# A change to a kernel

A Trainium2 kernel in raw Bass. Each change is traced through the code before it is run; then its result is given, and at the end why.

## The kernel

This version passes the check below. Parts that the changes do not touch are left out, as marked.

~~~python
import concourse.bass as bass
from concourse import mybir
from contextlib import ExitStack
def build_program(nc, x, src, dst, etype, eweight, conv_w, conv_b, lin_w, lin_b, bases, w_comp, out):
    fp32, bf16 = mybir.dt.float32, mybir.dt.bfloat16
    i32, u32 = mybir.dt.int32, mybir.dt.uint32
    ALU = mybir.AluOpType
    ACT = mybir.ActivationFunctionType
    AX = mybir.AxisListType
    ds = bass.ds
    P = 128
    N, D = x.shape
    E = src.shape[0]
    LAYERS = conv_w.shape[0]
    RELS, NB = w_comp.shape
    BLK = 125
    NBLK = N // BLK
    ROWL = E // BLK
    TILES = -(-E // P)
    TPB = 33
    NCHK = -(-TILES // TPB)
    LTILES = TILES - TPB * (NCHK - 1)
    LNODES = N - P * (NCHK - 1)
    PADN = 4095
    assert N == NBLK * BLK and E == ROWL * BLK and 0 < LNODES <= P
    BW = 5
    QW = BW * NBLK
    WIN = 256
    WUSE = WIN - 1
    UB = 5
    NBUK = UB * P
    SSTEP = 165
    NSMP = E // SSTEP // BLK
    GRP = 4
    GN = GRP * BW
    NGRP = -(-(N // BW) // GRP)
    CH = 480
    GPC = CH // GN
    NCH = -(-N // CH)
    LASTG = NGRP - GPC * (NCH - 1)
    CW = [CH] * (NCH - 1) + [N - CH * (NCH - 1)]
    SW = [CH] * (NCH - 1) + [LASTG * GN]
    COFF = [CH * NBLK * c for c in range(NCH)]
    ADJ = COFF[-1] + NBLK * SW[-1]
    UBT = 4
    NUB = -(-NBLK // UBT)
    WN = 48
    WBACK = 21
    LO = [P * j // TPB - WBACK for j in range(TPB)]
    MAGIC = 12582912.0
    EPS = 1e-5
    BIG = 6 * P
    TAILR = TILES - BIG
    LEFT = E - (TILES - 1) * P
    ctx = ExitStack()
    with ctx:
        def sb(name, shape, dt):
            return ctx.enter_context(nc.sbuf_tensor(name, shape, dt))
        def sem(name):
            return ctx.enter_context(nc.semaphore(name))
        arena = sb("arena", [P, ADJ], bf16)
# ... lines 62 to 81 left out
        def carve(byte, cols, dt, size):
            return arena[:, byte // 2:(byte + cols * size) // 2].bitcast(dt)
# ... lines 84 to 89 left out
        EW = UB * WIN
# ... lines 91 to 96 left out
        RAW = 7 * P
# ... lines 98 to 108 left out
        SLOTS = 4
# ... lines 110 to 116 left out
        OHC = 2 * P * GRP * 2
# ... lines 118 to 122 left out
        RB = CH * NBLK * 2
        h_old = [carve(RB * l, N, fp32, 4) for l in range(LAYERS)]
        basesS = carve(12544, NB * D, fp32, 4).rearrange("p (b d) -> p b d", b=NB)
        srcI = carve(14592, TILES, u32, 4)
        dl = carve(17920, TILES, fp32, 4)
# ... lines 128 to 130 left out
        coef = carve(2 * RB + 12800, TILES * NB, fp32, 4).rearrange("p (t b) -> p t b", b=NB)
# ... lines 132 to 135 left out
        aggf = carve(4 * RB + 16896, NB * P, fp32, 4).rearrange("p (b n) -> p b n", b=NB)
        bnst = carve(4 * RB + 18944, UBT * 8, fp32, 4).rearrange("p (t s) -> p t s", t=UBT)
        mv = carve(4 * RB + 19072, NBLK * 2, fp32, 4).rearrange("p (t s) -> p t s", s=2)
        rstd = carve(4 * RB + 19328, NBLK, fp32, 4)
        iota_w = carve(4 * RB + 19456, WN, fp32, 4)
        shift = carve(4 * RB + 20224, NBLK, fp32, 4)
        iota_wf = carve(4 * RB + 19712, P, fp32, 4)
        ystage = carve(4 * RB + 20480, 2 * D, fp32, 4).rearrange("p (s d) -> p s d", s=2)
        fst = carve(4 * RB + 21504, 16, fp32, 4)
        idxg = carve(4 * RB + 21632, TPB, u32, 4)
        x1r = carve(2 * RB, NCHK * D, fp32, 4).rearrange("p (s d) -> p s d", s=NCHK)
        gat = carve(5 * RB, TPB * D, fp32, 4).rearrange("p (j d) -> p j d", j=TPB)
        MS = 3
        mov = carve(5 * RB + 17408, MS * NB * WN, fp32, 4).rearrange("p (s b w) -> p s b w", s=MS, b=NB)
        zeros = arena[:, (5 * RB + 20480) // 2:(5 * RB + 20480) // 2 + 512]
        H4 = 12544
        g_h = [carve(H4 * l, N, fp32, 4) for l in range(LAYERS)]
        g_hs = carve(H4 * 3, N, fp32, 4)
        g_iota = carve(H4 * 4, N, fp32, 4)
        g_hot = carve(H4 * 5, N, fp32, 4)
        G0 = H4 * 6
        g_dst, g_src, g_w, g_ty = [carve(G0 + 3328 * a, TILES, dt, 4) for a, dt in enumerate((fp32, u32, fp32, fp32))]
        g_relw = carve(G0 + 4 * 3328, TILES, fp32, 4)
        g_coef = carve(G0 + 5 * 3328, TILES * NB, fp32, 4).rearrange("p (t b) -> p t b", b=NB)
        g_xb = carve(G0 + 33280, NBLK * D, fp32, 4).rearrange("p (s d) -> p s d", s=NBLK)
        g_tab = carve(G0 + 46080, NBLK * D, fp32, 4).rearrange("p (s d) -> p s d", s=NBLK)
        g_rows = carve(G0 + 58880, D, fp32, 4)
# ... lines 163 to 170 left out
        table_d = nc.dram_tensor("table_scratch", [N, D], fp32, kind="Internal").ap()
        dinv_d = nc.dram_tensor("dinv_scratch", [NBUK * BW], fp32, kind="Internal").ap()
        edge_d = [nc.dram_tensor(f"edge_scratch{a}", [P, TILES], dt, kind="Internal").ap()
                  for a, dt in enumerate((fp32, u32, fp32, fp32, fp32))]
        h_d = [nc.dram_tensor(f"h_scratch{l}", [P, N], fp32, kind="Internal").ap() for l in range(LAYERS)]
        x1_d = nc.dram_tensor("x1_scratch", [N, D], fp32, kind="Internal").ap()
        ps = ctx.enter_context(nc.psum_tensor("ps", [P, 8, 512], fp32))
# ... lines 178 to 212 left out
        s_agg = sem("aggregated")
        s_rd = sem("aggregate_read")
        s_exp = sem("exp_ready")
        s_h = sem("h_ready")
        s_hs = sem("h_stored")
        s_back = [sem(f"reloaded{r}") for r in range(6)]
        s_xb = sem("x_plus_bias")
        s_lin = sem("lin_ready")
        s_var = sem("variance_ready")
        s_std = sem("std_ready")
        s_shift = sem("shift_ready")
        s_x1 = sem("x1_ready")
        s_x1d = sem("x1_stored")
        s_x1r = sem("x1_rows_loaded")
        s_iw = sem("places_in_psum")
        s_pad = sem("edge_tail_padded")
        s_idx = sem("indices_ready")
        s_g = [sem(f"gathered{g}") for g in range(3)]
        s_m = sem("moving_ready")
        s_mu = sem("tile_done")
        s_zero = sem("zeros_made")
        s_fold = sem("chunk_folded")
        s_af = sem("chunk_sum_ready")
        s_fin = sem("chunk_transformed")
        s_fv = sem("chunk_variance")
        s_fs = sem("chunk_std")
        s_y = sem("chunk_normalised")
        s_out = sem("chunk_stored")
        s_flag = sem("flag_ready")
        s_vch = sem("dve_chain")
        s_ach = sem("act_chain")
        s_pch = sem("pool_chain")
# ... lines 245 to 257 left out
        e_exp = sem("g_exp_ready")
        e_h = sem("g_h_ready")
        e_lin = sem("g_product_ready")
        e_lc = sem("g_product_taken")
        e_var = sem("g_variance_ready")
        e_std = sem("g_std_ready")
        e_x1 = sem("g_x1_ready")
        e_x1d = sem("g_x1_stored")
        e_agg = sem("g_aggregate_copied")
        e_y = sem("g_result_ready")
        e_out = sem("g_result_stored")
        e_nop = sem("g_wait_taken")
        GG = TPB // 3
        NJ = 2 + 8 + NCH + 6
        def cover(j):
            need = min(N, (j + 1) * UBT * BLK)
            return -(-need // CH)
        def blocks_of(j):
            return range(UBT * j, min(NBLK, UBT * (j + 1)))
        def agg_bank(l, c):
            return c % 3 if l == 0 else c % 5
        block = ctx.enter_context(nc.Block())
        GC = UBT * BLK
        GW = [min(N, GC * (c + 1)) - GC * c for c in range(NUB)]
        PASSES = 1 + LAYERS + NB
        def general_sp(sp):
            sp.wait_ge(s_x1d, 16 * NUB)
            sp.wait_ge(s_zero, 3)
            sp.dma_start(hT[:, :], h_d[0]).then_inc(e_ld, 16)
            for t, a in ((g_dst, 4), (g_src, 1), (g_w, 3), (g_ty, 2)):
                sp.dma_start(t[:, :], edge_d[a]).then_inc(e_ld, 16)
            sp.dma_start(g_bases[:, :, :], bases.rearrange("b i o -> i b o")).then_inc(e_ld, 16)
            sp.dma_start(g_linb[:, :], lin_b.rearrange("(o d) -> o d", o=1).broadcast_to([P, D])).then_inc(e_ld, 16)
            sp.dma_start(g_xb[0:BLK], x.rearrange("(s p) d -> p s d", p=BLK)).then_inc(e_ld, 16)
            for l in range(LAYERS):
# ... lines 293 to 298 left out
            sp.wait_ge(e_out, 16)
        def general_pool(pool):
            pool.wait_ge(s_x1d, 16 * NUB)
            nc.gpsimd.iota(g_iota[:, :], pattern=[[1, N]], base=0, channel_multiplier=0, allow_small_or_imprecise_dtypes=True).then_inc(e_io, 1)
            nc.gpsimd.memset(g_rows[:, :], 1.0).then_inc(e_io, 1)
            nc.gpsimd.memset(g_zero[:, :], 0.0).then_inc(e_io, 1)
            nc.gpsimd.memset(g_nop[:, :], 0.0).then_inc(e_nop, 1)
            for p in range(1, PASSES):
                table = table_d if p <= LAYERS else x1_d
                if p <= LAYERS:
                    pool.wait_ge(e_td, 16 * p)
                else:
                    pool.wait_ge(e_x1d, 16)
                with pool.Fori(0, TILES) as t:
                    pool.wait_ge(e_idx, t + (TILES * (p - 1) + 1))
                    pool.wait_ge(e_nop, t + (TILES * (p - 1) + 1))
                    nc.gpsimd.tensor_tensor(g_nop[:, 0:1], epst[:, 0:1], epst[:, 0:1], ALU.add).then_inc(e_nop, 1)
                    nc.gpsimd.indirect_dma_start(out=g_rows[:, :], out_offset=None, in_=table,
                                                 in_offset=bass.IndirectOffsetOnAxis(ap=g_idx1[:, 0:1], axis=0)).then_inc(e_ga[p - 1], 16)
        def general_act(act):
            act.wait_ge(e_mm, TILES + 1)
            for c in range(NUB):
                ins = nc.scalar.activation(dinv_all[:, GC * c:GC * c + GW[c]], ps[:, c, 0:GW[c]], ACT.Sqrt, bias=onesf[:, 0:1])
                ins.then_inc(e_sq, 1)
            for l in range(LAYERS):
                for c in range(NUB):
                    act.wait_ge(e_min, NUB * l + c + 1)
                    nc.scalar.activation(work[:, 1, 0:GW[c]], work[:, 1, 0:GW[c]], ACT.Exp).then_inc(e_exp, 1)
            for r in range(2):
                act.wait_ge(e_var, r + 1)
                nc.scalar.activation(g_std[0:BLK, 0:NBLK], g_mv[0:BLK, :, 1], ACT.Sqrt, bias=epst[0:BLK, 0:1]).then_inc(e_std, 1)
        def general_dve(dve, link):
            V = nc.vector
# ... lines 332 to 341 left out
            def onehots(p):
                with dve.Fori(0, TILES) as t:
                    dve.wait_ge(e_mm, t + ((TILES + 1) * p + 1))
                    if p > 0:
                        V.tensor_copy(g_idx1[:, 0:1], g_src[:, ds(t, 1)]).then_inc(e_idx, 1)
                    if p <= LAYERS:
                        V.tensor_scalar(g_hot[:, :], g_iota[:, :], g_dst[:, ds(t, 1)], None, ALU.is_equal).then_inc(e_hot, 1)
                    else:
                        co = g_coef[:, ds(t, 1), p - 1 - LAYERS]
                        V.tensor_scalar(g_hot[:, :], g_iota[:, :], g_dst[:, ds(t, 1)], co, ALU.is_equal, ALU.mult).then_inc(e_hot, 1)
                dve.wait_ge(e_mm, (TILES + 1) * (p + 1))
# ... lines 353 to 378 left out
            def take(n, j, into):
                b0, nb = blocks_of(j)[0], len(blocks_of(j))
                dve.wait_ge(e_lin, NUB * n + j + 1)
                o = into[0:BLK, b0:b0 + nb, :]
                V.tensor_tensor(o, ps[0:BLK, 7, 0:nb * D].rearrange("p (s d) -> p s d", d=D), o, ALU.add).then_inc(e_lc, 1)
            def norm(r, v):
                for s in range(NBLK):
                    link(V.bn_stats(g_bn[0:BLK, 0:6], v[0:BLK, s, :]))
                    ins = V.bn_aggr(g_mv[0:BLK, s, :], g_bn[0:BLK, 0:6])
                    ins.then_inc(e_var, 1) if s == NBLK - 1 else link(ins)
                dve.wait_ge(e_std, r + 1)
                link(V.reciprocal(g_std[0:BLK, 0:NBLK], g_std[0:BLK, 0:NBLK]))
                for s in range(NBLK):
                    ins = V.tensor_scalar(v[0:BLK, s, :], v[0:BLK, s, :], g_mv[0:BLK, s, 0:1], g_std[0:BLK, s:s + 1], ALU.subtract, ALU.mult)
                    ins.then_inc((e_x1, e_y)[r], 1) if s == NBLK - 1 else link(ins)
# ... lines 394 to 409 left out
        def general_pe(pe):
            T = nc.tensor
            pe.wait_ge(e_io, 3)
            pe.wait_ge(e_ld, 16 * 8)
            def tiles(p):
                with pe.Fori(0, TILES) as t:
                    if p > 0:
                        pe.wait_ge(e_ga[p - 1], t * 16 + 16)
                    pe.wait_ge(e_hot, t + (TILES * p + 1))
                    for c in range(NUB):
                        last = T.matmul(ps[:, c, 0:GW[c]], g_rows[:, :], g_hot[:, GC * c:GC * c + GW[c]],
                                        start=False, stop=False, skip_group_check=True)
                    last.then_inc(e_mm, 1)
            def clear():
                for c in range(NUB):
                    last = T.matmul(ps[:, c, 0:GW[c]], g_zero[:, :], g_iota[:, 0:GW[c]],
                                    start=True, stop=False, skip_group_check=True)
                last.then_inc(e_mm, 1)
# ... lines 428 to 466 left out
        def _(sp):
# ... lines 468 to 495 left out
            sp.dma_start(srcI[:, :], edge_d[1]).then_inc(s_back[0], 16)
            sp.dma_start(dl[:, :], edge_d[0]).then_inc(s_back[0], 16)
            sp.dma_start(basesS[:, :, :], bases.rearrange("b i o -> i b o")).then_inc(s_back[0], 16)
            sp.dma_start(wE[:, :], edge_d[3]).then_inc(s_back[1], 16)
            sp.dma_start(tyE[:, :], edge_d[2]).then_inc(s_back[1], 16)
            sp.dma_start(linbB[:, :], lin_b.rearrange("(o d) -> o d", o=1).broadcast_to([P, D])).then_inc(s_back[1], 16)
            for l in range(1, LAYERS):
                sp.wait_ge(s_h, NCH * l)
# ... lines 504 to 510 left out
            FULL = P * (NCHK - 1)
# ... lines 512 to 514 left out
            with sp.If(covered == 1):
                sp.wait_ge(s_x1d, 16 * NUB)
                sp.dma_start(x1r[:, 0:NCHK - 1, :], x1_d[0:FULL, :].rearrange("(s p) d -> p s d", p=P)).then_inc(s_x1r, 16)
                sp.dma_start(x1r[0:LNODES, NCHK - 1, :], x1_d[FULL:N, :]).then_inc(s_x1r, 16)
                with sp.Fori(0, NCHK - 1) as c:
                    sp.wait_ge(s_y, c + 1)
                    sp.dma_start(out_v[ds(c, 1), :, :].rearrange("s p d -> (s p) d"), ystage[:, 0, :]).then_inc(s_out, 16)
                sp.wait_ge(s_y, NCHK)
                sp.dma_start(out[FULL:N, :], ystage[0:LNODES, 0, :]).then_inc(s_out, 16)
                sp.wait_ge(s_out, 16 * NCHK)
            with sp.Else():
                general_sp(sp)
        @block.gpsimd
        def _(pool):
            for a in range(4):
                nc.gpsimd.memset(raws[a][:, 6, :], PADN if a == 0 else 0).then_inc(s_pad, 1)
            nc.gpsimd.iota(thr[:, :], pattern=[[BW, NBUK]], base=0, channel_multiplier=0, allow_small_or_imprecise_dtypes=True).then_inc(s_iota, 1)
            nc.gpsimd.iota(thr_g[:, :], pattern=[[BW * P, UB]], base=0, channel_multiplier=BW, allow_small_or_imprecise_dtypes=True).then_inc(s_iota, 1)
            nc.gpsimd.iota(iota_f[:, :], pattern=[[1, P]], base=0, channel_multiplier=-1, allow_small_or_imprecise_dtypes=True).then_inc(s_iota, 1)
            nc.gpsimd.iota(iota_v[:, :, :], pattern=[[1, P], [0, 2]], base=0, channel_multiplier=0, allow_small_or_imprecise_dtypes=True).then_inc(s_iota, 1)
            nc.gpsimd.iota(baseT[:, :], pattern=[[P, TILES]], base=0, channel_multiplier=0, allow_small_or_imprecise_dtypes=True).then_inc(s_iota, 1)
            nc.gpsimd.memset(ones[:, :], 1.0).then_inc(s_const, 1)
            nc.gpsimd.memset(onesf[:, :], 1.0).then_inc(s_const, 1)
# ... lines 538 to 541 left out
            edges_of = [a.rearrange("(n o) -> n o", o=1) for a in (dst, src)]
            pool.wait_ge(s_idxs, 1)
            for b in range(UB):
                nc.gpsimd.indirect_dma_start(out=swin[:, b, :], out_offset=None, in_=edges_of[0],
                                             in_offset=bass.IndirectOffsetOnAxis(ap=idx_s[:, b:b + 1], axis=0)).then_inc(s_swin, 16)
            pool.wait_ge(s_idxw, 1)
            for b in range(UB):
                for a, win in enumerate((dwin, ewin)):
                    nc.gpsimd.indirect_dma_start(out=win[:, b, 0:WUSE], out_offset=None, in_=edges_of[a],
                                                 in_offset=bass.IndirectOffsetOnAxis(ap=idx_w[:, b:b + 1], axis=0)).then_inc(s_bwin, 16)
            for t in range(NUB + 1):
                if t < NUB:
                    b0, nb = blocks_of(t)[0], len(blocks_of(t))
                    pool.wait_ge(s_hi, t + 1)
                    wk = work[0:BLK, t % 3, 0:nb * D].rearrange("p (s d) -> p s d", d=D)
                    nc.gpsimd.tensor_tensor(wk, wk, u[0:BLK, b0:b0 + nb, 0, :], ALU.subtract).then_inc(s_r1, 1)
                if t >= 1:
                    b0, nb = blocks_of(t - 1)[0], len(blocks_of(t - 1))
                    pool.wait_ge(s_mid, t)
                    wk = work[0:BLK, (t - 1) % 3, 0:nb * D].rearrange("p (s d) -> p s d", d=D)
                    nc.gpsimd.tensor_tensor(u[0:BLK, b0:b0 + nb, 2, :], wk, u[0:BLK, b0:b0 + nb, 1, :], ALU.subtract).then_inc(s_u, 1)
            pool.wait_ge(s_agg, NCH * (LAYERS - 1) + 5)
            nc.gpsimd.iota(iota_w[:, :], pattern=[[1, WN]], base=0, channel_multiplier=0, allow_small_or_imprecise_dtypes=True).then_inc(s_zero, 1)
            nc.gpsimd.memset(carry[:, :], 0.0).then_inc(s_zero, 1)
            pool.wait_ge(s_agg, NCH * (LAYERS - 1) + 6)
            nc.gpsimd.memset(zeros[:, :], 0.0).then_inc(s_zero, 1)
            pool.wait_ge(s_flag, 1)
            covered = pool.value_load(flag[0:1, 0:1], min_val=0, max_val=1)
            with pool.If(covered == 1):
                def gathers(c, first, count=TPB):
                    for g in range(-(-count // GG)):
                        pool.wait_ge(s_idx, 3 * c + g + 1)
                        if not first:
                            pool.wait_ge(s_mu, TPB * c - TPB + GG * (g + 1))
                        pool.wait_ge(s_x1d, 16 * NUB)
                        if not first or g:
                            pool.wait_ge(s_pch, c * 3 + g)
                        nc.gpsimd.tensor_tensor(fst[:, 12:13], epst[:, 0:1], epst[:, 0:1], ALU.add).then_inc(s_pch, 1)
                        for j in range(GG * g, min(count, GG * (g + 1))):
                            nc.gpsimd.indirect_dma_start(out=gat[:, j, :], out_offset=None, in_=x1_d,
                                                         in_offset=bass.IndirectOffsetOnAxis(ap=idxg[:, j:j + 1], axis=0)).then_inc(s_g[g], 16)
                gathers(0, True)
                with pool.Fori(1, NCHK - 1) as c:
                    gathers(c, False)
                gathers(NCHK - 1, False, count=LTILES)
            with pool.Else():
                general_pool(pool)
        @block.scalar
        def _(act):
            for a in range(3):
                act.wait_ge(s_raw[a], 48)
                nc.scalar.copy(rawf[a][:, 0:6, :], raws[a][:, 0:6, :]).then_inc(s_rawf, 1)
                nc.scalar.copy(rawf[a][0:TAILR, 6, :], raws[a][0:TAILR, 6, :]).then_inc(s_rawf, 1)
            n = 0
            def take(dest, rows, cols):
                nonlocal n
                act.wait_ge(s_job, n + 1)
                nc.scalar.copy(dest, ps[0:rows, n % 7, 0:cols]).then_inc(s_ev, 1)
                n += 1
            take(wT[:, :, :].rearrange("p l d -> p (l d)"), P, LAYERS * D)
# ... lines 602 to 626 left out
            def write_block(c, i, slot):
                region = adj[:, COFF[c]:COFF[c] + NBLK * SW[c]].rearrange("p (s n) -> p s n", s=NBLK)
                k = GPC * c + 2 * i + slot
                act.wait_ge(s_blk, k + 1)
                at = i * (2 * GN) + slot * GN
                nc.scalar.copy(region[:, :, at:at + GN], ps[:, 3 + k % SLOTS, 0:GN * NBLK].rearrange("p (n s) -> p s n", s=NBLK), saturate=False).then_inc(s_ach, 1)
                counts = ps[:, 3 + k % SLOTS, 0:GN * NBLK]
                nc.scalar.activation(above[k % SLOTS], counts, ACT.Relu, bias=minus7[:, 0:1], accum_out=over[:, k:k + 1]).then_inc(s_adj, 1)
            def parts(l, t):
                if t < NUB:
                    b0, nb = blocks_of(t)[0], len(blocks_of(t))
                    act.wait_ge(s_uf, NUB * l + t + 1)
                    nc.scalar.copy(u[0:BLK, b0:b0 + nb, 0, :], work[0:BLK, t % 3, 0:nb * D].rearrange("p (s d) -> p s d", d=D)).then_inc(s_hi, 1)
                if 0 < t <= NUB:
                    b0, nb = blocks_of(t - 1)[0], len(blocks_of(t - 1))
                    act.wait_ge(s_r1, NUB * l + t)
                    nc.scalar.copy(u[0:BLK, b0:b0 + nb, 1, :], work[0:BLK, (t - 1) % 3, 0:nb * D].rearrange("p (s d) -> p s d", d=D)).then_inc(s_mid, 1)
            def exps(l, c):
                act.wait_ge(s_rd, 2 * NCH * l + 2 * c + 2)
                nc.scalar.activation(work[:, 1, 0:CW[c]], work[:, 1, 0:CW[c]], ACT.Exp).then_inc(s_exp, 1)
# ... lines 647 to 667 left out
            for j in range(NUB + 1):
                if j < NUB:
                    b0, nb = blocks_of(j)[0], len(blocks_of(j))
                    act.wait_ge(s_var, j + 1)
                    nc.scalar.activation(rstd[0:BLK, b0:b0 + nb], mv[0:BLK, b0:b0 + nb, 1], ACT.Sqrt, bias=epst[0:BLK, 0:1]).then_inc(s_std, 1)
                if j > 0:
                    b0, nb = blocks_of(j - 1)[0], len(blocks_of(j - 1))
                    act.wait_ge(s_shift, j)
                    for q in range(b0, b0 + nb):
                        ins = nc.scalar.activation(xb[0:BLK, q, :], xb[0:BLK, q, :], ACT.Identity, bias=shift[0:BLK, q:q + 1], scale=rstd[0:BLK, q:q + 1])
                        ins.then_inc(s_x1, 1) if q == b0 + nb - 1 else ins.then_inc(s_ach, 1)
            act.wait_ge(s_flag, 1)
            covered = act.value_load(flag[0:1, 0:1], min_val=0, max_val=1)
            with act.If(covered == 1):
                act.wait_ge(s_zero, 3)
                nc.scalar.copy(ps[:, 4, 0:WN], iota_w[:, :]).then_inc(s_iw, 1)
                with act.Fori(0, NCHK) as c:
                    act.wait_ge(s_fv, c + 1)
                    nc.scalar.activation(fst[:, 8:9], fst[:, 7:8], ACT.Sqrt, bias=epst[:, 0:1]).then_inc(s_fs, 1)
            with act.Else():
                general_act(act)
        @block.vector
        def _(dve):
            chain = [0]
            def link(ins):
                chain[0] = chain[0] + 1
                ins.then_inc(s_vch, 1)
                dve.wait_ge(s_vch, chain[0])
            def rolled(lo, hi, links, body):
                start = chain[0]
                with dve.Fori(lo, hi) as i:
                    chain[0] = (i - lo) * links + start
                    body(i)
                chain[0] = start + links * (hi - lo)
            V = nc.vector
# ... lines 703 to 707 left out
            for k in range(NSMP):
                V.tensor_scalar(cmp[0:BLK, k, :], thr[0:BLK, :], samp[0:BLK, k:k + 1], None, ALU.is_gt).then_inc(s_cmp, 1)
            dve.wait_ge(s_cnt, 1)
            link(V.tensor_scalar(pos[:, 0, :], ps[:, 7, 0:UB], float(SSTEP), float(-SSTEP), ALU.mult, ALU.add))
# ... lines 712 to 735 left out
            link(V.tensor_scalar(hif[:, :, :], hif[:, :, :], MAGIC, None, ALU.subtract))
            V.scalar_tensor_tensor(swf[:, :, :], hif[:, :, :], float(-BLK), swf[:, :, :], ALU.mult, ALU.add).then_inc(s_win, 1)
            for b in range(UB):
                link(V.tensor_scalar(dwf[:, b, :], dwf[:, b, :], thr_g[:, b:b + 1], None, ALU.subtract))
            link(V.memset(dwf[:, :, WUSE:WIN], -1.0))
            V.scalar_tensor_tensor(hif[:, :, :], dwf[:, :, :], float(NBLK), hif[:, :, :], ALU.mult, ALU.add).then_inc(s_win, 1)
            for b in range(UB):
                for k in range(BW):
# ... lines 744 to 753 left out
            BANK0 = [0, 1, 2, 7, 0, 1, 2]
            def onehots(k, pair, first, groups=2):
                if not first:
                    dve.wait_ge(s_blk, k - (SLOTS - 2))
                for a in range(2):
                    w = (P, QW)[a]
                    codes = sT[a][:, ds(k * 8, 8 * groups)].rearrange("p (j t) -> p j t", t=2)
                    V.tensor_tensor(hot[pair][a][:, 0:GRP * groups, 0:w, :], iota_v[:, None, 0:w, :].broadcast_to([P, GRP * groups, w, 2]),
                                    codes[:, :, None, :].broadcast_to([P, GRP * groups, w, 2]), ALU.is_equal).then_inc(s_hot, 1)
            def scaled(l, t):
                b0, nb = blocks_of(t)[0], len(blocks_of(t))
                dve.wait_ge(s_w, NUB * l + t + 1)
                if t >= 3:
                    dve.wait_ge(s_u, NUB * l + t - 2)
                bank = BANK0[t] if l == 0 else 5 + t % 3
                wk = work[0:BLK, t % 3, 0:nb * D].rearrange("p (s d) -> p s d", d=D)
                V.tensor_tensor(wk, ps[0:BLK, bank, 0:nb * D].rearrange("p (s d) -> p s d", d=D),
                                dinv_col[0:BLK, b0:b0 + nb, None].broadcast_to([BLK, nb, D]), ALU.mult).then_inc(s_uf, 1)
# ... lines 772 to 803 left out
            def relation(r):
                link(V.scalar_tensor_tensor(relw[:, :], tyE[:, :], float(r), wE[:, :], ALU.is_equal, ALU.mult))
                for b in range(NB):
                    s = compB[:, r * NB + b:r * NB + b + 1]
                    if r == 0:
                        link(V.tensor_scalar(coef[:, :, b], relw[:, :], s, None, ALU.mult))
                    else:
                        link(V.scalar_tensor_tensor(coef[:, :, b], relw[:, :], s, coef[:, :, b], ALU.mult, ALU.add))
# ... lines 812 to 837 left out
            for c in range(NCH):
                post(1, c)
                if c == 0:
                    V.tensor_scalar(totals[:, 2:3], excess[:, :], 0.0, float(E) / P, ALU.is_equal, ALU.mult).then_inc(s_tot, 1)
                elif c <= RELS // 2:
                    relation(c - 1)
            L = LAYERS - 1
# ... lines 845 to 859 left out
            for t in range(NUB + 1):
                if t < NUB:
# ... lines 862 to 867 left out
                    for q in range(nb):
                        ins = V.bn_aggr(mv[0:BLK, b0 + q, :], bnst[0:BLK, q, 0:6])
                        ins.then_inc(s_var, 1) if q == nb - 1 else link(ins)
                    dve.wait_ge(s_var, t + 1)
                if t > 0:
                    b0, nb = blocks_of(t - 1)[0], len(blocks_of(t - 1))
                    dve.wait_ge(s_std, t)
                    link(V.reciprocal(rstd[0:BLK, b0:b0 + nb], rstd[0:BLK, b0:b0 + nb]))
                    V.scalar_tensor_tensor(shift[0:BLK, b0:b0 + nb], mv[0:BLK, b0:b0 + nb, 0], -1.0, rstd[0:BLK, b0:b0 + nb],
                                           ALU.mult, ALU.mult).then_inc(s_shift, 1)
            dve.wait_ge(s_x1, NUB)
            dve.wait_ge(s_back[0], 48)
            before = chain[0]
            dve.wait_ge(s_flag, 1)
            covered = dve.value_load(flag[0:1, 0:1], min_val=0, max_val=1)
            with dve.If(covered == 1):
                def indices(c, g, count=TPB):
                    w = min(count, GG * (g + 1)) - GG * g
                    V.tensor_copy(idxg[:, GG * g:GG * g + w], srcI[:, ds(c * TPB + GG * g, w)]).then_inc(s_idx, 1)
                for g in range(3):
                    indices(0, g)
                dve.wait_ge(s_iw, 1)
                dve.wait_ge(s_x1r, 32)
                def moving(c, j, first):
                    if not first:
                        dve.wait_ge(s_mu, c * TPB + (j - MS + 1))
                    V.scalar_tensor_tensor(mov[:, j % MS, :, :], ps[:, 4:5, 0:WN].broadcast_to([P, NB, WN]),
                                           dl[:, ds(c * TPB + j, 1)],
                                           coef[:, ds(c * TPB + j, 1), :].rearrange("p t b -> p (t b)")[:, :, None].broadcast_to([P, NB, WN]),
                                           ALU.is_equal, ALU.mult).then_inc(s_m, 1)
                def fold(c, count=TPB):
                    dve.wait_ge(s_mu, c * TPB + count)
                    link(V.tensor_tensor(acc[:, :], ps[:, 0, 0:NB * P], carry[:, :], ALU.add))
                    V.tensor_copy(carry[:, :], ps[:, 1, 0:NB * P]).then_inc(s_fold, 1)
                    dve.wait_ge(s_fold, c + 1)
                def stats(c):
                    dve.wait_ge(s_fin, c + 1)
                    yv = ystage[:, 1, :]
                    link(V.tensor_tensor(yv, ps[:, 3, 0:D], x1r[:, ds(c, 1), :].rearrange("p s d -> p (s d)"), ALU.add))
                    link(V.bn_stats(fst[:, 0:6], yv))
                    V.memset(fst[:, 10:11], 0.0)
                    V.bn_aggr(fst[:, 6:8], fst[:, 0:6]).then_inc(s_fv, 1)
                def norm(c, first):
                    dve.wait_ge(s_fs, c + 1)
                    link(V.reciprocal(fst[:, 9:10], fst[:, 8:9]))
                    if not first:
                        dve.wait_ge(s_out, c * 16)
                    V.tensor_scalar(ystage[:, 0, :], ystage[:, 1, :], fst[:, 6:7], fst[:, 9:10], ALU.subtract, ALU.mult).then_inc(s_y, 1)
                    dve.wait_ge(s_y, c + 1)
                def chunk(c, head, second=False, count=TPB, following=TPB):
                    at_stats, at_norm = (17, 21) if count == TPB else (11, 13)
                    for j in range(count):
                        moving(c, j, head and j < MS)
                        if j == 1 and not head:
                            fold(c - 1)
                        if j == 8 and not head:
                            dve.wait_ge(s_mu, c * TPB + 6)
                            V.tensor_tensor(aggf[:, :, :].rearrange("p b n -> p (b n)"), ps[:, 2, 0:NB * P], acc[:, :], ALU.add).then_inc(s_af, 1)
                        if j == at_stats and not head:
                            stats(c - 1)
                        if j == at_norm and not head:
                            norm(c - 1, second)
                        for g in range(-(-following // GG)):
                            if j == min(GG * g + 5, TPB - 1):
                                dve.wait_ge(s_g[g], 16 * GG * (c + 1))
                                indices(c + 1, g, following)
                chunk(0, True)
                chunk(1, False, second=True)
                rolled(2, NCHK - 2, 4, lambda c: chunk(c, False))
                chunk(NCHK - 2, False, following=LTILES)
                chunk(NCHK - 1, False, count=LTILES, following=0)
                fold(NCHK - 1, LTILES)
                V.tensor_copy(aggf[:, :, :].rearrange("p b n -> p (b n)"), acc[:, :]).then_inc(s_af, 1)
                stats(NCHK - 1)
                norm(NCHK - 1, False)
            with dve.Else():
                chain[0] = before
                general_dve(dve, link)
        @block.tensor
        def _(pe):
            T = nc.tensor
            pe.wait_ge(s_const, 6)
            pe.wait_ge(s_cmp, NSMP)
            for b in range(UB):
                for k in range(NSMP):
                    last = T.matmul(ps[:, 7, b:b + 1], cmp[0:BLK, k, P * b:P * (b + 1)], ones[0:BLK, 0:1], start=(k == 0), stop=(k == NSMP - 1))
            last.then_inc(s_cnt, 1)
            n = 0
            def job(parts):
                nonlocal n
                if n >= 7:
                    pe.wait_ge(s_ev, n - 6)
                for o0, o1, src_ap, rows in parts:
                    last = T.transpose(ps[0:src_ap.shape[1], n % 7, o0:o1], src_ap, ident[0:rows, 0:rows])
                last.then_inc(s_job, 1)
                n += 1
            pe.wait_ge(s_wl, 64)
# ... lines 965 to 985 left out
            def products(l, j):
                bank = BANK0[j] if l == 0 else 5 + j % 3
                for q, s in enumerate(blocks_of(j)):
                    last = T.matmul(ps[0:BLK, bank, D * q:D * (q + 1)], hT[:, BLK * s:BLK * (s + 1)],
                                    wT[:, l, :], start=True, stop=True)
                last.then_inc(s_w, 1)
            def build(k, slot, first, c=None, q0=0, count=0):
                pe.wait_ge(s_hot, k // 2 * 2 + 2)
                if not first:
                    pe.wait_ge(s_adj, k - (SLOTS - 1))
                done = 0
                for at in range(2 * GRP):
# ... lines 998 to 1000 left out
                    if at == 2 * GRP - 1:
                        last.then_inc(s_blk, 1)
                    while done < count * (at + 1) // (2 * GRP):
                        one_row(0, c, q0 + done // 3, done % 3, first=(q0 == 0))
                        done += 1
            def one_row(l, c, s, k, first=False, end=False):
                region = adj[0:BLK, COFF[c]:COFF[c] + NBLK * SW[c]].rearrange("p (s n) -> p s n", s=NBLK)
                return T.matmul(ps[:, agg_bank(l, c), 0:CW[c]], u[0:BLK, s, k, :], region[:, s, 0:CW[c]],
                                start=(first and s == 0 and k == 0), stop=(end and k == 2))
            def rows(l, c, s, first=False, end=False):
                for k in range(3):
                    last = one_row(l, c, s, k, first, end)
                return last
            def own_loops(l, c):
                lo, end = CH * c, CH * c + CW[c]
                while lo < end:
                    s = lo // BLK
                    hi = min(end, BLK * (s + 1))
                    for k in range(3):
                        T.matmul(ps[:, agg_bank(l, c), lo - CH * c:hi - CH * c], u[0:BLK, s, k, :], identb[0:BLK, lo - BLK * s:hi - BLK * s],
                                 start=False, stop=False)
                    lo = hi
# ... lines 1023 to 1030 left out
            for c in range(1, NCH):
# ... lines 1032 to 1047 left out
                own_loops(0, c - 1)
                rows(0, c - 1, NBLK - 1, end=True).then_inc(s_agg, 1)
            pe.wait_ge(s_adj, NGRP)
            pe.wait_ge(s_rd, 2 * (NCH - 1 - 3) + 1)
            for s in range(NBLK - 1):
                rows(0, NCH - 1, s, first=(s == 0))
            own_loops(0, NCH - 1)
            rows(0, NCH - 1, NBLK - 1, end=True).then_inc(s_agg, 1)
            for l in range(1, LAYERS):
                for j in range(NUB):
# ... lines 1058 to 1061 left out
                for c in range(NCH):
                    if c >= 5:
                        pe.wait_ge(s_rd, 2 * NCH * l + 2 * (c - 5) + 1)
                    if l == LAYERS - 1 and c == 1:
                        pe.wait_ge(s_tot, 3)
                        pe.wait_ge(s_dl, 1)
                        T.matmul(ps[0:1, 7, 0:3], onesf[:, 0:1], totals[:, 0:3], start=True, stop=True).then_inc(s_totp, 1)
                    for s in range(NBLK - 1):
                        if c == 0 and s % UBT == 0:
# ... lines 1071 to 1074 left out
                    own_loops(l, c)
                    rows(l, c, NBLK - 1, end=True).then_inc(s_agg, 1)
            pe.wait_ge(s_flag, 1)
            pe.wait_ge(s_hs, 16 * LAYERS + 16)
            pe.wait_ge(s_back[0], 48)
            for j in range(NUB):
                pe.wait_ge(s_h, NCH * (LAYERS - 1) + cover(j))
                if j >= 3:
                    pe.wait_ge(s_var, j - 2)
                for q, s in enumerate(blocks_of(j)):
                    for k in range(LAYERS + 1):
                        hk = h_old[k] if k < LAYERS else hT
                        last = T.matmul(ps[0:BLK, 5 + j % 3, D * q:D * (q + 1)], hk[:, BLK * s:BLK * (s + 1)], linT[:, k, :],
                                        start=(k == 0), stop=(k == LAYERS))
                last.then_inc(s_lin, 1)
            pe.wait_ge(s_flag, 1)
            covered = pe.value_load(flag[0:1, 0:1], min_val=0, max_val=1)
            with pe.If(covered == 1):
                pe.wait_ge(s_zero, 3)
                pe.wait_ge(s_x1, NUB)
                NPREV = sum(1 for j in range(TPB) if LO[j] < 0)
                def tile(c, j, count):
                    if j % GG == 0:
                        pe.wait_ge(s_g[j // GG], c * (16 * GG) + 16 * min(GG, count - j))
                    pe.wait_ge(s_m, c * TPB + (j + 1))
                    cuts = [(2, LO[j], min(0, LO[j] + WN)), (0, max(0, LO[j]), min(P, LO[j] + WN)), (1, max(P, LO[j]), LO[j] + WN)]
                    off = {0: 0, 1: -P, 2: P}
                    for bank, a, b in cuts:
                        if a >= b:
                            continue
                        o = ps[:, bank, 0:NB * P].rearrange("p (b n) -> p b n", b=NB)[:, :, a + off[bank]:b + off[bank]]
                        last = T.matmul(o, gat[:, j, :], mov[:, j % MS, :, a - LO[j]:b - LO[j]], start=False, stop=False, skip_group_check=True)
                    last.then_inc(s_mu, 1)
                def finish(c):
                    pe.wait_ge(s_af, c + 1)
                    for b in range(NB):
                        last = T.matmul(ps[:, 3, 0:D], aggf[:, b, :], basesS[:, b, :], start=(b == 0), stop=(b == NB - 1))
                    last.then_inc(s_fin, 1)
                def chunk(c, head, count=TPB):
                    if not head:
                        pe.wait_ge(s_fold, c)
                    for bank in (2, 0, 1):
                        T.matmul(ps[:, bank, 0:NB * P], zeros[:, 0:P], zeros[:, 0:NB * P], start=True, stop=False, skip_group_check=True)
                    for j in range(count):
                        tile(c, j, count)
                        if j == min(12, count - 5) and not head:
                            finish(c - 1)
                chunk(0, True)
                with pe.Fori(1, NCHK - 1) as c:
                    chunk(c, False)
                chunk(NCHK - 1, False, LTILES)
                finish(NCHK - 1)
            with pe.Else():
                general_pe(pe)
_INS = ['x', 'src', 'dst', 'edge_type_8', 'edge_weight', 'L0_gnn_conv_w', 'L0_gnn_conv_b', 'L0_gnn_lin_w',
        'L0_gnn_lin_b', 'L1_gnn_bases', 'L1_gnn_w_comp']
_OUTS = [((3125, 128), 'float32')]
def kernel(**inputs):
# ... lines 1133 to 1138 left out
    for name in _INS:
        a = _np.ascontiguousarray(inputs[name])
        arrays[f"in_{name}_dram"] = a
        args.append(nc.dram_tensor(f"in_{name}_dram", a.shape, _mybir.dt.from_np(a.dtype), kind="ExternalInput").ap())
    for i, (shape, dtype) in enumerate(_OUTS):
        dt = _mybir.dt.from_np(_np.dtype(dtype))
        args.append(nc.dram_tensor(f"out_{i}_dram", shape, dt, kind="ExternalOutput").ap())
# ... lines 1146 to 1150 left out
~~~

## The check

Each version is built for the chip and then run in the instruction-level simulator with its race detector on. The run must end, and the outputs must be finite and agree with the reference within bounds. A version can fail by a data race, a semaphore race, a deadlock, NaN or inf, wrong values, a read of memory that it has not written, or a refusal by the build. The simulator fills memory that was never written with NaN and refuses most reads of bytes that still belong to an earlier tile. The race detector takes semaphore waits and drains, with what follows from them, as order. Queue order serves between TensorE's matmuls and transposes, except in the row-tile case below; on another engine it does not order a compute instruction's write after an earlier compute instruction's read, whatever the distance. It also counts as data races, when nothing orders them, two engines on one PSUM bank and 32-partition quadrant, reads included; two matmuls from different row tiles of one tiling mode into one bank and quadrant; and two Pool instructions in which different Q7 cores both read or both write the same 16 partitions, the cores being counted from each operand's start partition. A wait on an engine's compute instruction covers its earlier compute instructions. Most reads of SBUF or PSUM bytes last written under another tensor's name are refused, padding included.

## Change 1, to the kernel above

~~~diff
--- before.py
+++ after.py
@@ -18,6 +18,9 @@
     ROWL = E // BLK
     TILES = -(-E // P)
     TPB = 33
+    BT = 3
+    TB = TPB // BT
+    GB = [0, 12, 24, TPB]
     NCHK = -(-TILES // TPB)
     LTILES = TILES - TPB * (NCHK - 1)
     LNODES = N - P * (NCHK - 1)
@@ -145,9 +148,10 @@
         idxg = carve(4 * RB + 21632, TPB, u32, 4)
         x1r = carve(2 * RB, NCHK * D, fp32, 4).rearrange("p (s d) -> p s d", s=NCHK)
         gat = carve(5 * RB, TPB * D, fp32, 4).rearrange("p (j d) -> p j d", j=TPB)
-        MS = 3
-        mov = carve(5 * RB + 17408, MS * NB * WN, fp32, 4).rearrange("p (s b w) -> p s b w", s=MS, b=NB)
-        zeros = arena[:, (5 * RB + 20480) // 2:(5 * RB + 20480) // 2 + 512]
+        MS = 4
+        mov = carve(5 * RB + 21504, MS * BT * NB * WN, fp32, 4).rearrange("p (s i b w) -> p s i b w", s=MS, i=BT, b=NB)
+        places = arena[:, (5 * RB + 17408) // 2:(5 * RB + 17408) // 2 + TPB * WN // 2 * 2].rearrange("p (j w) -> p j w", w=WN)
+        zeros = arena[:, (5 * RB + 30720) // 2:(5 * RB + 30720) // 2 + 512]
         H4 = 12544
         g_h = [carve(H4 * l, N, fp32, 4) for l in range(LAYERS)]
         g_hs = carve(H4 * 3, N, fp32, 4)
@@ -224,12 +228,12 @@
         s_x1 = sem("x1_ready")
         s_x1d = sem("x1_stored")
         s_x1r = sem("x1_rows_loaded")
-        s_iw = sem("places_in_psum")
         s_pad = sem("edge_tail_padded")
         s_idx = sem("indices_ready")
-        s_g = [sem(f"gathered{g}") for g in range(3)]
+        s_g = [sem(f"gathered{q}") for q in range(TB)]
+        s_oh = sem("places_ready")
         s_m = sem("moving_ready")
-        s_mu = sem("tile_done")
+        s_mu = sem("tiles_done")
         s_zero = sem("zeros_made")
         s_fold = sem("chunk_folded")
         s_af = sem("chunk_sum_ready")
@@ -267,7 +271,6 @@
         e_y = sem("g_result_ready")
         e_out = sem("g_result_stored")
         e_nop = sem("g_wait_taken")
-        GG = TPB // 3
         NJ = 2 + 8 + NCH + 6
         def cover(j):
             need = min(N, (j + 1) * UBT * BLK)
@@ -569,17 +572,15 @@
             covered = pool.value_load(flag[0:1, 0:1], min_val=0, max_val=1)
             with pool.If(covered == 1):
                 def gathers(c, first, count=TPB):
-                    for g in range(-(-count // GG)):
+                    for g in range(sum(1 for a in GB if a < count)):
                         pool.wait_ge(s_idx, 3 * c + g + 1)
-                        if not first:
-                            pool.wait_ge(s_mu, TPB * c - TPB + GG * (g + 1))
                         pool.wait_ge(s_x1d, 16 * NUB)
                         if not first or g:
                             pool.wait_ge(s_pch, c * 3 + g)
                         nc.gpsimd.tensor_tensor(fst[:, 12:13], epst[:, 0:1], epst[:, 0:1], ALU.add).then_inc(s_pch, 1)
-                        for j in range(GG * g, min(count, GG * (g + 1))):
+                        for j in range(GB[g], min(count, GB[g + 1])):
                             nc.gpsimd.indirect_dma_start(out=gat[:, j, :], out_offset=None, in_=x1_d,
-                                                         in_offset=bass.IndirectOffsetOnAxis(ap=idxg[:, j:j + 1], axis=0)).then_inc(s_g[g], 16)
+                                                         in_offset=bass.IndirectOffsetOnAxis(ap=idxg[:, j:j + 1], axis=0)).then_inc(s_g[j // BT], 16)
                 gathers(0, True)
                 with pool.Fori(1, NCHK - 1) as c:
                     gathers(c, False)
@@ -680,7 +681,6 @@
             covered = act.value_load(flag[0:1, 0:1], min_val=0, max_val=1)
             with act.If(covered == 1):
                 act.wait_ge(s_zero, 3)
-                nc.scalar.copy(ps[:, 4, 0:WN], iota_w[:, :]).then_inc(s_iw, 1)
                 with act.Fori(0, NCHK) as c:
                     act.wait_ge(s_fv, c + 1)
                     nc.scalar.activation(fst[:, 8:9], fst[:, 7:8], ACT.Sqrt, bias=epst[:, 0:1]).then_inc(s_fs, 1)
@@ -882,21 +882,30 @@
             covered = dve.value_load(flag[0:1, 0:1], min_val=0, max_val=1)
             with dve.If(covered == 1):
                 def indices(c, g, count=TPB):
-                    w = min(count, GG * (g + 1)) - GG * g
-                    V.tensor_copy(idxg[:, GG * g:GG * g + w], srcI[:, ds(c * TPB + GG * g, w)]).then_inc(s_idx, 1)
+                    a, w = GB[g], min(count, GB[g + 1]) - GB[g]
+                    if w > 0:
+                        V.tensor_copy(idxg[:, a:a + w], srcI[:, ds(c * TPB + a, w)]).then_inc(s_idx, 1)
+                def spots(c, g, count=TPB):
+                    a, w = GB[g], min(count, GB[g + 1]) - GB[g]
+                    if w > 0:
+                        V.tensor_tensor(places[:, a:a + w, :], iota_w[:, None, :].broadcast_to([P, w, WN]),
+                                        dl[:, ds(c * TPB + a, w)][:, :, None].broadcast_to([P, w, WN]), ALU.is_equal).then_inc(s_oh, 1)
                 for g in range(3):
                     indices(0, g)
-                dve.wait_ge(s_iw, 1)
+                dve.wait_ge(s_zero, 3)
+                spots(0, 0)
                 dve.wait_ge(s_x1r, 32)
-                def moving(c, j, first):
-                    if not first:
-                        dve.wait_ge(s_mu, c * TPB + (j - MS + 1))
-                    V.scalar_tensor_tensor(mov[:, j % MS, :, :], ps[:, 4:5, 0:WN].broadcast_to([P, NB, WN]),
-                                           dl[:, ds(c * TPB + j, 1)],
-                                           coef[:, ds(c * TPB + j, 1), :].rearrange("p t b -> p (t b)")[:, :, None].broadcast_to([P, NB, WN]),
-                                           ALU.is_equal, ALU.mult).then_inc(s_m, 1)
-                def fold(c, count=TPB):
-                    dve.wait_ge(s_mu, c * TPB + count)
+                def moving(c, q, head, n=BT):
+                    if BT * q in GB:
+                        dve.wait_ge(s_oh, 3 * c + (GB.index(BT * q) + 1))
+                    if q >= MS:
+                        dve.wait_ge(s_mu, c * TB + (q - MS + 1))
+                    elif not head and q < TB % MS:
+                        dve.wait_ge(s_mu, c * TB - (TB % MS - 1 - q))
+                    V.tensor_tensor(mov[:, q % MS, 0:n, :, :], places[:, BT * q:BT * q + n, None, :].broadcast_to([P, n, NB, WN]),
+                                    coef[:, ds(c * TPB + BT * q, n), :][:, :, :, None].broadcast_to([P, n, NB, WN]), ALU.mult).then_inc(s_m, 1)
+                def fold(c, batches=TB):
+                    dve.wait_ge(s_mu, c * TB + batches)
                     link(V.tensor_tensor(acc[:, :], ps[:, 0, 0:NB * P], carry[:, :], ALU.add))
                     V.tensor_copy(carry[:, :], ps[:, 1, 0:NB * P]).then_inc(s_fold, 1)
                     dve.wait_ge(s_fold, c + 1)
@@ -915,28 +924,33 @@
                     V.tensor_scalar(ystage[:, 0, :], ystage[:, 1, :], fst[:, 6:7], fst[:, 9:10], ALU.subtract, ALU.mult).then_inc(s_y, 1)
                     dve.wait_ge(s_y, c + 1)
                 def chunk(c, head, second=False, count=TPB, following=TPB):
-                    at_stats, at_norm = (17, 21) if count == TPB else (11, 13)
-                    for j in range(count):
-                        moving(c, j, head and j < MS)
-                        if j == 1 and not head:
+                    at_stats, at_norm = (6, 7) if count == TPB else (4, 4)
+                    for q in range(-(-count // BT)):
+                        moving(c, q, head, min(BT, count - BT * q))
+                        if q == 1 and not head:
                             fold(c - 1)
-                        if j == 8 and not head:
-                            dve.wait_ge(s_mu, c * TPB + 6)
+                            indices(c, 2, count)
+                        if q == 0 and not head:
+                            indices(c, 1, count)
+                        if q in (2, 6):
+                            spots(c, (q + 2) // 4, count)
+                        if q == 9:
+                            spots(c + 1, 0, following)
+                        if q == 3 and not head:
+                            dve.wait_ge(s_mu, c * TB + 2)
                             V.tensor_tensor(aggf[:, :, :].rearrange("p b n -> p (b n)"), ps[:, 2, 0:NB * P], acc[:, :], ALU.add).then_inc(s_af, 1)
-                        if j == at_stats and not head:
+                        if q == at_stats and not head:
                             stats(c - 1)
-                        if j == at_norm and not head:
+                        if q == at_norm and not head:
                             norm(c - 1, second)
-                        for g in range(-(-following // GG)):
-                            if j == min(GG * g + 5, TPB - 1):
-                                dve.wait_ge(s_g[g], 16 * GG * (c + 1))
-                                indices(c + 1, g, following)
+                        if q == 7:
+                            indices(c + 1, 0, following)
                 chunk(0, True)
                 chunk(1, False, second=True)
                 rolled(2, NCHK - 2, 4, lambda c: chunk(c, False))
                 chunk(NCHK - 2, False, following=LTILES)
                 chunk(NCHK - 1, False, count=LTILES, following=0)
-                fold(NCHK - 1, LTILES)
+                fold(NCHK - 1, -(-LTILES // BT))
                 V.tensor_copy(aggf[:, :, :].rearrange("p b n -> p (b n)"), acc[:, :]).then_inc(s_af, 1)
                 stats(NCHK - 1)
                 norm(NCHK - 1, False)
@@ -1092,19 +1106,20 @@
             with pe.If(covered == 1):
                 pe.wait_ge(s_zero, 3)
                 pe.wait_ge(s_x1, NUB)
-                NPREV = sum(1 for j in range(TPB) if LO[j] < 0)
                 def tile(c, j, count):
-                    if j % GG == 0:
-                        pe.wait_ge(s_g[j // GG], c * (16 * GG) + 16 * min(GG, count - j))
-                    pe.wait_ge(s_m, c * TPB + (j + 1))
+                    q = j // BT
+                    if j % BT == 0:
+                        pe.wait_ge(s_g[q], c * (16 * BT) + 16 * min(BT, count - j))
+                        pe.wait_ge(s_m, c * TB + (q + 1))
                     cuts = [(2, LO[j], min(0, LO[j] + WN)), (0, max(0, LO[j]), min(P, LO[j] + WN)), (1, max(P, LO[j]), LO[j] + WN)]
                     off = {0: 0, 1: -P, 2: P}
                     for bank, a, b in cuts:
                         if a >= b:
                             continue
                         o = ps[:, bank, 0:NB * P].rearrange("p (b n) -> p b n", b=NB)[:, :, a + off[bank]:b + off[bank]]
-                        last = T.matmul(o, gat[:, j, :], mov[:, j % MS, :, a - LO[j]:b - LO[j]], start=False, stop=False, skip_group_check=True)
-                    last.then_inc(s_mu, 1)
+                        last = T.matmul(o, gat[:, j, :], mov[:, q % MS, j % BT, :, a - LO[j]:b - LO[j]], start=False, stop=False, skip_group_check=True)
+                    if j % BT == BT - 1 or j == count - 1:
+                        last.then_inc(s_mu, 1)
                 def finish(c):
                     pe.wait_ge(s_af, c + 1)
                     for b in range(NB):
@@ -1117,7 +1132,7 @@
                         T.matmul(ps[:, bank, 0:NB * P], zeros[:, 0:P], zeros[:, 0:NB * P], start=True, stop=False, skip_group_check=True)
                     for j in range(count):
                         tile(c, j, count)
-                        if j == min(12, count - 5) and not head:
+                        if j == min(14, count - 3) and not head:
                             finish(c - 1)
                 chunk(0, True)
                 with pe.Fori(1, NCHK - 1) as c:
~~~

### Trace

1. The hunks, in order.
 - Constants: adds `BT = 3`, `TB = 11`, `GB = [0, 12, 24, 33]`.
 - Carves: `MS` becomes 4, `mov` moves and grows, `places` (bf16) is new, and `zeros` moves from `5 * RB + 20480` to `5 * RB + 30720`.
 - Semaphores: `s_iw` goes, `s_g` has 11 members, `s_oh` is new, and `s_mu` counts batches. `GG` goes.
 - Pool gathers: groups follow `GB`, the `s_mu` wait is removed, and increments go to `s_g[j // BT]`.
 - ScalarE: the PSUM bank 4 copy of `iota_w` goes.
 - DVE: `indices`, new `spots`, `moving` per batch, `fold` and the schedule in `chunk`.
 - PE: `tile` waits per batch, and `finish` moves to `min(14, count - 3)`.

2. Sizes. N = 3125 from `_OUTS`, so NBLK = 25, NCH = 7, and CW is six times 480 then 245. The assert gives NCHK = 25 and LNODES = 53, so TILES lies in 793..825. E is not printed. A value of 103125 satisfies the divisions by 125 and by SSTEP (625 samples, NSMP 5) and gives TILES = 806, LTILES = 14. That matches the old last-chunk position 13. `basesS` spans 12544 to 14592, so NB = 4. RB = 480 * 25 * 2 = 24000 bytes. NGRP = 157, LASTG = 13, and the last SW is 260. ADJ = 72000 + 6500 = 78500 elements, or 157000 bytes.

3. Do the new carves overlap one another or leave the arena? `gat` takes 16896 bytes from 120000. `places` is 33 * 48 * 2 = 3168 bytes at 137408, ending at 140576. `mov` is 4 * 3 * 4 * 48 * 4 = 9216 bytes at 141504, ending at 150720. `zeros` is 1024 bytes at 150720, ending at 151744, below 157000. They are disjoint and in bounds.

4. What else lives in those bytes? The arena is also the adjacency `adj`, as `COFF` and `RB` show: chunk c starts at byte 24000 * c. Chunk 5 is 120000..144000 and chunk 6 is 144000..157000. The old `zeros` ended at 141504, inside chunk 5. The new `zeros` and the top of `mov` are inside chunk 6. Who holds each write back until PE has finished with chunk 6?

5. `mov` first. Its writer is DVE's `moving`, after `dve.wait_ge(s_x1, NUB)`. `s_x1` depends on the linear products, which wait `s_h` up to `NCH * (LAYERS - 1) + cover(j)`, with cover(6) = 7. PE issues them after its last `rows(...).then_inc(s_agg, 1)`. All chunk 6 reads are therefore over, and `mov` is closed. `places` is in chunk 5 and its writer `spots` has the same wait ahead of it, so it is closed too.

6. `zeros` next. The writer is on Pool: `pool.wait_ge(s_agg, NCH * (LAYERS - 1) + 6)`, then `nc.gpsimd.memset(zeros[:, :], 0.0)`. No hunk touches this wait. In the last layer PE increments `s_agg` once per chunk, at the end of each c. The value 7 * (LAYERS - 1) + 6 is reached when c = 5 ends. PE then starts c = 6, whose reads are `region[:, s, 0:245]` with row pitch 260.

7. Are the reads really on those bytes? `zeros` starts 6720 bytes into chunk 6, at element 3360, and ends before element 3872. Block s = 12 holds 3120..3379, and columns 240..244 are elements 3360..3364, which are read. Block s = 13 reads 3380..3624 and s = 14 reads 3640..3884. All three meet the memset, on partitions 0..124. The reads are the moving operand of `one_row`, three matmuls per block.

8. Could another wait hold Pool back? Its preceding waits are `s_agg` at +5 and the s_u work before it. Its `s_flag` wait comes after the memset. Nothing between the +6 wait and the memset depends on c = 6. On PE, the wait at c = 6 is `s_rd` at 2 * NCH * l + 3, about chunk 1's read and not about Pool. PE's wait on `s_zero` comes only in the final branch. The pair has no order in either direction: the memset may begin as c = 5 finishes while PE streams c = 6. The left-out wait in PE's inner loop is guarded by c == 0 and s % UBT == 0 as printed, so it gives no order at c = 6. Zeros landing before s = 12 would also drop edges there.

9. Remaining places: removed gather waits. `indices(c + 1, 0)` follows `moving(c, 7)`, which waited `s_mu` at 11c + 4, so tiles 0..11 are done. `indices(c, 1)` follows `moving(c, 0)`, which waited 11c - 2, so nine earlier batches (tiles 0..26) are done, covering 12..23. `indices(c, 2)` follows `fold(c - 1)`, which waits for all batches. The `s_idx` order 3c + 1, 2, 3 is kept. `gat` and `idxg` are covered.

10. `mov` slots: q = 0 reuses slot 0 from q = 8 of the earlier chunk, needing 11c - 2, which is waited. q = 1 needs 11c - 1 and q = 2 needs 11c, both waited. q = 3 reuses q = 7, covered by the earlier wait. For q = 4 the wait is 11c + 1, batch 0. These close.

11. `places` reuse: `spots(c, 1)` at q = 2 replaces tiles read at q 4..7 of the previous chunk, finished through `s_m`, PE and `s_mu`. `spots(c + 1, 0)` at q = 9 follows a wait for batch 5, past q = 3. `s_oh` reaches 3c + 2 before q = 4 and 3c + 3 before q = 8. `iota_w` is covered by `dve.wait_ge(s_zero, 3)`. The operands have at most three free dimensions and lie in SBUF, with no GpSimd access to PSUM.

12. Deadlock: `finish(c - 1)` after tile 14 needs `s_af`, made by DVE at q = 3, which needs batches 0 and 1. `stats` at q = 6 needs `s_fin`, after batch 4. In the last chunk (14 tiles, 5 batches) `finish` comes after tile 11 and `stats` at q = 4 after `moving(c, 4)`. No cycle appears.

13. Weighing: the batching protocol itself holds. The relocated `zeros` is written by Pool under a wait sized for chunk 5 while PE still reads chunk 6, in the common path before the branch, on every schedule unordered. Damaged values may follow, but the forecast is that the race detector reports the memset against the chunk 6 matmuls first.

Verdict before the run: it fails with a data race (chance of passing: 4 in 100).

### Result

The version failed with a data race.

~~~text
RaceCondition: Single-core race (core 0)
WRITE(arena) without proper synchronization with prior op READ(arena) which is PE instruction #3213, but this WRITE is only synchronized with PE instructions through #3210.
Prior Instruction I-7642 :  PE Matmult out=[dt.float32@ps_set+512:[[4096, 128], [1, 245]]] in=[dt.float8e5@arena_set+150500:[[157000, 125], [1, 245]], dt.bfloat16@u_set+256:[[9600, 125], [1, 128]]] start_tensor_calc=False stop_tensor_calc=False tile_size=(128, 128) tile_position=(0, 0) 
Current Instruction I-265 :  PL Memset wait:S[aggregated]>=20 out=[dt.bfloat16@arena_set+75360:[[78500, 128], [1, 512]]] mode=Const constant=0  update:S[zeros_made]++1
~~~

## Trying a fix

Steps 6 and 8 name this wait. Pool's memset waits for `S[aggregated]>=20`, synchronised only through PE #3210; #3213 reads 245 bytes from 150500, meeting `zeros` at 150720. The memset needs the last count, `NCH * LAYERS` = 21; waiting leaves the carves alone.

~~~diff
--- before.py
+++ after.py
@@ -567,5 +567,5 @@
             nc.gpsimd.iota(iota_w[:, :], pattern=[[1, WN]], base=0, channel_multiplier=0, allow_small_or_imprecise_dtypes=True).then_inc(s_zero, 1)
             nc.gpsimd.memset(carry[:, :], 0.0).then_inc(s_zero, 1)
-            pool.wait_ge(s_agg, NCH * (LAYERS - 1) + 6)
+            pool.wait_ge(s_agg, NCH * LAYERS)
             nc.gpsimd.memset(zeros[:, :], 0.0).then_inc(s_zero, 1)
             pool.wait_ge(s_flag, 1)
~~~

The last `s_agg` increment sits on PE's final aggregation matmul and covers all earlier reads of the adjacency, so the memset follows them. PE asks for `s_zero` only in the branch, after that increment, so no wait cycle arises. The later memset still precedes every reader. Left-out carves near byte 150720, or a fault in the batching that this race hid, remain the risk; the printed slot and count arithmetic closes. Chance of passing: 85 in 100.

The patched version passed the check.

The run confirms that waiting for `NCH * LAYERS` removes the race and reaches no deadlock; the patched version was not run on a chip. The patch cures the fault and keeps the batching. It gives up the overlap of the memset with chunk 6 of the last layer. Another place is the carves: `zeros` at byte 140576, right after `places`, and `mov` moved up to 141600 would keep `zeros` inside chunk 5. This placement was not run, and left-out carves could also hold bytes there.

## Why change 1 failed

The check sets the rule: a write must be ordered after earlier reads of its bytes. Before the change `zeros` held bytes 140480 to 141504, inside chunk 5, which spans 138500 to 150500, so the +6 wait covered the last read of them. The Trainium skill, on its page "Trainium Architecture — The Big Picture", calls unsynced concurrent access to the same memory a real hazard, so a chip could read zeroed counts in the last layer. Actual damage there: not run.

The trace in hindsight. Steps 6 and 8 decided it: the +6 wait ends at chunk 5 while the new `zeros` lies in chunk 6. The cause is right, but the chunk addresses are not. Step 4's "chunk c starts at byte 24000 * c" is false: the message gives 78500 + 12000 * c, so its "120000..144000" is 138500..150500 and "144000..157000" is 150500..157000. Step 5's "`places` is in chunk 5" is false: 137408..140576 spans chunks 4 and 5. Step 7's "6720 bytes into chunk 6" is 220, and its blocks 12, 13 and 14 are blocks 0 to 4. Step 8's "before s = 12" should name those blocks too. The layout rested on left-out lines defining `adj`. The pass of the patched version supports steps 9 to 12 on batching in the simulator.

To carry over. When a scratch buffer moves inside an arena that other data still occupies, recompute which chunks now share its bytes, in the element size actually used, and check that its writes are ordered after the last accesses to those chunks that overlap it.
